# A change to a kernel

A Trainium2 kernel in raw Bass for eight cores. Each change is traced through the code before it is run; then its result is given, and at the end why.

## The inputs

From the reference program:

~~~python
kernel_name = 'mk_seq_preln_d1_jaxref_1024_f5beac'
def setup_inputs(seed: int = 0):
    np.random.seed(seed)
    _w = jnp.asarray
    def _L0_attn_setup():
        import jax, jax.numpy as jnp
        import numpy as np
        HEADS = 16
        key = jax.random.key(seed)
        k0, k1, k2, k3 = jax.random.split(key, 4)
        B, S, E, D = (4, 2048, 1024, 64)
        return {'x': jax.random.normal(k0, (B, S, E), dtype=jnp.float32), 'Wq': jax.random.normal(k1, (E, D), dtype=jnp.float32) * E ** (-0.5), 'Wk': jax.random.normal(k2, (E, D), dtype=jnp.float32) * E ** (-0.5), 'Wv': jax.random.normal(k3, (E, D), dtype=jnp.float32) * E ** (-0.5)}
    _L0_attn_in = _L0_attn_setup()
    def _L0_ffn_setup():
        import jax, jax.numpy as jnp
        import numpy as np
        DIM = 1024
        def _reference_tuple_inner(x, W_r, W_k, W_v, mu_r, mu_k):
            B, T, C = x.shape
            x_prev = jnp.concatenate([jnp.zeros((B, 1, C), x.dtype), x[:, :-1, :]], axis=1)
            xr = mu_r * x + (1.0 - mu_r) * x_prev
            xk = mu_k * x + (1.0 - mu_k) * x_prev
            r = jax.nn.sigmoid(jnp.einsum('btc,dc->btd', xr, W_r))
            k = jnp.einsum('btc,dc->btd', xk, W_k)
            k_act = jnp.square(jax.nn.relu(k))
            out = r * jnp.einsum('btc,dc->btd', k_act, W_v)
            new_state = x[:, -1, :]
            return (out, new_state)
        key = jax.random.key(seed)
        ks = jax.random.split(key, 6)
        B, T, C = (8, 2048, DIM)
        x = jax.random.normal(ks[0], (B, T, C), dtype=jnp.float32)
        s = 1.0 / np.sqrt(C)
        W_r = jax.random.uniform(ks[1], (C, C), jnp.float32, -s, s)
        W_k = jax.random.uniform(ks[2], (C, C), jnp.float32, -s, s)
        W_v = jax.random.uniform(ks[3], (C, C), jnp.float32, -s, s)
        mu_r = jax.random.uniform(ks[4], (C,), jnp.float32)
        mu_k = jax.random.uniform(ks[5], (C,), jnp.float32)
        return {'x': x, 'W_r': W_r, 'W_k': W_k, 'W_v': W_v, 'mu_r': mu_r, 'mu_k': mu_k}
    _L0_ffn_in = _L0_ffn_setup()
    _d = {
        "L0_attn_x": _L0_attn_in["x"],
        "L0_attn_Wq": _L0_attn_in["Wq"],
        "L0_attn_Wk": _L0_attn_in["Wk"],
        "L0_attn_Wv": _L0_attn_in["Wv"],
        "L0_ffn_W_r": _L0_ffn_in["W_r"],
        "L0_ffn_W_k": _L0_ffn_in["W_k"],
        "L0_ffn_W_v": _L0_ffn_in["W_v"],
        "L0_ffn_mu_r": _L0_ffn_in["mu_r"],
        "L0_ffn_mu_k": _L0_ffn_in["mu_k"],
    }
    _x0 = _d["L0_attn_x"]
    _d["L0_attn_x"] = jax.random.normal(jax.random.fold_in(jax.random.key(seed), 1), (4, 4096, 1024), dtype=_x0.dtype)
    del _x0
    return _d
~~~

## The kernel

This version passes the check below. Parts that the changes do not touch are left out, as marked.

~~~python
import numpy as np
from contextlib import ExitStack
import concourse.bass as bass
import concourse.mybir as mybir
from concourse.bass_utils import run_bass_kernel_spmd
F32 = mybir.dt.float32
BF16 = mybir.dt.bfloat16
AF = mybir.ActivationFunctionType
ALU = mybir.AluOpType
AX = mybir.AxisListType
S = 4096
C = 1024
D = 64
CT = 8
KT = 32
TT = 32
TOWN = 16
EPS = 1e-5
RC = 1.0 / C
NX = [1, 1, 1, 1, 2, 2, 4, 4, 4, 4, 4, 4]
NB = 64
T_PIECE = 30
T_TR = 25
T_MX = 40
T_EXP = {512: 77, 1024: 110}
T_FILL = {512: 25, 1024: 40}
FBLK = [1, 2, 3, 0]
LN2SEQ = [3] + list(range(4, 16)) + [0, 1, 2]
LN2OUT = list(range(16))
_PROGRAM_CACHE = {}
def t_after(i, h):
    if i % 4 == 3 and h == 2:
        return (i - 3) // 2
    if i % 4 == 1 and h == 0 and i > 5:
        return (i - 3) // 2
    return None
def unit_counts(groups):
    units = [u for g in groups for u in g]
    ends = [sum(len(g) for g in groups[:n + 1]) for n in range(len(groups))]
    after = {}
# ... lines 41 to 43 left out
    for i in range(4, TT):
        for h in range(4):
            credit += T_PIECE
            if t_after(i, h) is not None:
                credit += T_TR
            if h == 2 and i % 4 == 1 and i > 5:
# ... lines 50 to 88 left out
def build_program():
    nc = bass.Bass("TRN2", target_bir_lowering=False)
    x_in = nc.dram_tensor("x_in", [2048, C], F32, kind="ExternalInput").ap()
    xt_in = nc.dram_tensor("xt_in", [TT, 128, C], F32, kind="ExternalInput").ap()
    wqkv_in = nc.dram_tensor("wqkv_in", [128, CT * 192], F32, kind="ExternalInput").ap()
    wr_in = nc.dram_tensor("wr_in", [128, 8 * C], F32, kind="ExternalInput").ap()
    wk_in = nc.dram_tensor("wk_in", [128, 8 * C], F32, kind="ExternalInput").ap()
    wv2_in = nc.dram_tensor("wv2_in", [128, 8 * C], F32, kind="ExternalInput").ap()
    mu_in = nc.dram_tensor("mu_in", [128, 16], F32, kind="ExternalInput").ap()
    xh_in = nc.dram_tensor("xh_in", [128, 8], F32, kind="ExternalInput").ap()
    hmask_in = nc.dram_tensor("hmask_in", [128, 1], F32, kind="ExternalInput").ap()
    id_in = nc.dram_tensor("id_in", [128, 128], F32, kind="ExternalInput").ap()
    y_out = nc.dram_tensor("y_out", [2048, C], F32, kind="ExternalOutput").ap()
    groups = unit_order()
    units = [u for g in groups for u in g]
    NU = len(units)
# ... lines 105 to 111 left out
    for n, g in enumerate(groups):
        for u in g:
# ... lines 114 to 120 left out
            if u[1] == 3072:
                halo_unit[u[0]] = e_
            cnt += 2 if u[2] == 1024 else 1
            ps_after.append(cnt)
    mx_first = {}
# ... lines 126 to 134 left out
    for u in range(NU):
        if u >= NF2:
            f_of.append((u - NF2 + 2) % 3)
            f_off.append(0)
            continue
        if units[u][2] == 1024:
            bank += bank % 2
# ... lines 142 to 162 left out
    with ctx:
        identf = e(nc.sbuf_tensor("identf", [128, 128], F32))
        identb = e(nc.sbuf_tensor("identb", [128, 128], BF16))
        identc = e(nc.sbuf_tensor("identc", [128, 128], BF16))
        onesb = e(nc.sbuf_tensor("onesb", [128, 128], BF16))
        wmean = e(nc.sbuf_tensor("wmean", [128, 192], F32))
        gj = e(nc.sbuf_tensor("gj", [128, 2, 128], BF16))
        mu = e(nc.sbuf_tensor("mu", [128, 16], F32))
        hmask = e(nc.sbuf_tensor("hmask", [128, 1], F32))
        xh = e(nc.sbuf_tensor("xh", [128, 8], F32))
        onesf = e(nc.sbuf_tensor("onesf", [128, 128], F32))
        mhalf = e(nc.sbuf_tensor("mhalf", [128, 2], F32))
        dumb = e(nc.sbuf_tensor("dumb", [128, 4], F32))
        nmean = e(nc.sbuf_tensor("nmean", [128, TT], F32))
        ssq = e(nc.sbuf_tensor("ssq", [128, TT], F32))
        vpe = e(nc.sbuf_tensor("vpe", [128, TT], F32))
        rstd = e(nc.sbuf_tensor("rstd", [128, TT], F32))
        so = e(nc.sbuf_tensor("so", [128, TOWN], F32))
        sp = e(nc.sbuf_tensor("sp", [128, TOWN], F32))
        nmean2 = e(nc.sbuf_tensor("nmean2", [128, TOWN], F32))
        vpe2 = e(nc.sbuf_tensor("vpe2", [128, TOWN], F32))
        rstd2 = e(nc.sbuf_tensor("rstd2", [128, TOWN], F32))
        nmr2 = e(nc.sbuf_tensor("nmr2", [128, TOWN], F32))
        negm = e(nc.sbuf_tensor("negm", [128, KT], F32))
        ellp = e(nc.sbuf_tensor("ellp", [128, KT * 8], F32))
        ell = e(nc.sbuf_tensor("ell", [128, KT], F32))
        rell = e(nc.sbuf_tensor("rell", [128, KT], F32))
        hx = e(nc.sbuf_tensor("hx", [128, 16], F32))
        hs = e(nc.sbuf_tensor("hs", [128, 8], F32))
        hz = e(nc.sbuf_tensor("hz", [128, 8], F32))
        junkL = e(nc.sbuf_tensor("junkL", [128, 3, 1024 + KT], BF16))
        def opens(cms):
            return [cm.__enter__() for cm in cms]
        def closes(cms):
            for cm in reversed(cms):
                cm.__exit__(None, None, None)
        wc_cm = [nc.sbuf_tensor("wqkvc", [128, CT, 194], BF16)]
        wqkvc, = opens(wc_cm)
        closes(wc_cm)
        vs = e(nc.sbuf_tensor("vs", [128, KT * D], BF16))
        xf_cm = [nc.sbuf_tensor("xf", [128, TOWN, D], F32)]
        xf, = [e(cm) for cm in xf_cm]
        p0_cm = [nc.sbuf_tensor("P0", [128, 16, 2048], BF16)]
        P0, = opens(p0_cm)
        closes(p0_cm)
        w_cm = [nc.sbuf_tensor("wqkvf", [128, CT, 192], F32),
                nc.sbuf_tensor("wqkvb", [128, CT, 192], BF16)]
        wqkvf, wqkvb = opens(w_cm)
        closes(w_cm)
        x1_cm = [nc.sbuf_tensor("x1", [128, TOWN, C], F32)]
        x1, = [e(cm) for cm in x1_cm]
        r1a_cm = [nc.sbuf_tensor("xT", [128, TT, CT, 128], BF16)]
        xT, = opens(r1a_cm)
        closes(r1a_cm)
        r1b_cm = [nc.sbuf_tensor("wr", [128, 8, C], BF16),
                  nc.sbuf_tensor("wk", [128, 8, C], BF16),
                  nc.sbuf_tensor("wv2", [128, 8, C], BF16),
                  nc.sbuf_tensor("z1T", [128, 8, 1040], BF16)]
        wr, wk, wv2, z1T = [e(cm) for cm in r1b_cm]
        fold_cm = [nc.sbuf_tensor("fold", [128, 896], F32),
                   nc.sbuf_tensor("qq", [128, 4, 2, 128], BF16),
                   nc.sbuf_tensor("vt", [128, KT, D], BF16)]
        fold, qq, vt = opens(fold_cm)
        closes(fold_cm)
        r1c_cm = [nc.sbuf_tensor("xr", [128, 8, 512], BF16),
                  nc.sbuf_tensor("z1", [128, 2, C], BF16),
                  nc.sbuf_tensor("z1k", [128, C], BF16),
                  nc.sbuf_tensor("fill1", [128, 448], F32)]
        xr, z1, z1k, _f1 = [e(cm) for cm in r1c_cm]
        r2a_cm = [nc.sbuf_tensor("qk", [128, 2, S], BF16),
                  nc.sbuf_tensor("Prot", [128, 4, 2048], BF16),
                  nc.sbuf_tensor("junk", [128, 3, 1024], BF16)]
        qk, Prot, junk = opens(r2a_cm)
        closes(r2a_cm)
        qk1, qk2 = qk[:, 0, :], qk[:, 1, :]
        r2b_cm = [nc.sbuf_tensor("dxk", [128, 2, 8, 512], BF16),
                  nc.sbuf_tensor("rr", [128, 4, C], BF16),
                  nc.sbuf_tensor("ka", [128, 8, 512], BF16),
                  nc.sbuf_tensor("tmp", [128, C], F32),
                  nc.sbuf_tensor("out_tok", [128, TOWN, D], F32),
                  nc.sbuf_tensor("rl", [128, 2, 1024], BF16)]
# ... lines 244 to 246 left out
        F = [e(nc.psum_tensor(f"F{i}", [128, 1024], F32)) for i in range(2)]
        tx_cm = [nc.psum_tensor(f"tx{i}", [128, 8, 128], BF16) for i in range(2)]
        tx = opens(tx_cm)
        closes(tx_cm)
        pj_cm = [nc.psum_tensor(f"pj{i}", [128, 512], F32) for i in range(4)]
        pj = opens(pj_cm)
        closes(pj_cm)
        mt_cm = [nc.psum_tensor(f"mt{i}", [128, 2, 512], BF16) for i in range(4)]
        mt = opens(mt_cm)
        closes(mt_cm)
        F.append(e(nc.psum_tensor("F2", [128, 1024], F32)))
        tb_cm = [nc.psum_tensor(f"tb{i}", [128, 8, 128], BF16) for i in range(2)]
        tb = opens(tb_cm)
        closes(tb_cm)
        tf_cm = [nc.psum_tensor(f"tf{i}", [128, 512], F32) for i in range(2)]
        tf = opens(tf_cm)
        closes(tf_cm)
        mxp = pj[3]
        mxt = mt[3][:, :, 0:256]
        acc = e(nc.psum_tensor("acc", [128, TOWN, D], F32))
        sem = lambda name: e(nc.semaphore(name))
        D_ID = sem("D_ID")
        D_W = sem("D_W")
        D_C = sem("D_C")
        D_XT = [sem(f"D_XT{s}") for s in range(len(NX))]
        D_R = [sem(f"D_R{t}") for t in range(TOWN)]
        D_WR = sem("D_WR")
        D_WK = sem("D_WK")
        D_WV2 = sem("D_WV2")
        D_T2 = [sem(f"D_T2{i}") for i in range(2)]
        D_Y = sem("D_Y")
        V_C = sem("V_C")
        P_CS = sem("P_CS")
        V_W = sem("V_W")
        P_PR = sem("P_PR")
        V_ST = sem("V_ST")
        G_ST = sem("G_ST")
        V_E = sem("V_E")
        V_V = sem("V_V")
        P_T = sem("P_T")
        V_T = sem("V_T")
        P_MX = sem("P_MX")
        V_MX = sem("V_MX")
        P_S = sem("P_S")
        A_EXP = sem("A_EXP")
        V_VS = sem("V_VS")
        P_O = sem("P_O")
        A_TOK = sem("A_TOK")
        G_XF = sem("G_XF")
        V_X1 = sem("V_X1")
        V_ST2 = sem("V_ST2")
        R_ST2 = sem("R_ST2")
        V_NM = sem("V_NM")
        A_SD = sem("A_SD")
        A_Z1 = sem("A_Z1")
        P_T2 = sem("P_T2")
        V_T2 = sem("V_T2")
        A_T2 = sem("A_T2")
        G_C0 = sem("G_C0")
        V_D = sem("V_D")
        V_XR = sem("V_XR")
        V_XK = sem("V_XK")
        P_R = sem("P_R")
        A_SIG = sem("A_SIG")
        P_K = sem("P_K")
        A_RL = sem("A_RL")
        A_KA = sem("A_KA")
        P_F = sem("P_F")
        V_TMP = sem("V_TMP")
        V_Y = sem("V_Y")
        P_H = sem("P_H")
        V_H = sem("V_H")
        G_H = sem("G_H")
        block = e(nc.Block())
        def own_p(kt):
            return P0[:, kt, :] if kt < 16 else Prot[:, kt % 4, :]
        xt_of = [n for n, w in enumerate(NX) for _ in range(w)]
        xt_at = [sum(NX[:n]) for n in range(len(NX))]
        def vkt(kt):
            return vt[:, kt, :]
        c_blk = lambda q: 16 + 512 * (FBLK[q] % 2)
        xr_n = lambda q, j: 8 + j if q == 0 else 2 * q + 10 + j // 2
        xk_n = lambda q: 8 + q
        LN2GRP = [(3, 8), (8, 16), (0, 3)]
        ln2_grp = lambda t_: 0 if 3 <= t_ < 8 else 1 if t_ >= 8 else 2
        x1_n = lambda q, j: 2 + 4 * q + j
        NP2 = 3
        X1SEQ = [1, 0, 2, 3, 4]
        vx1_n = lambda s: (X1SEQ.index(s) if s < 5 else s) + 1
        LASTCS = [slice(0, 512), slice(512, 768), slice(768, 1024)]
        last_f = lambda cs: tf[0][:, 0:256] if cs.start == 768 else f_unit("V", 3, 3)[:, cs]
        FSEQ = []
        for q in range(4):
            FSEQ += [(kind, q, i) for kind in "RKV" for i in range(4)]
        f_at = {p: i for i, p in enumerate(FSEQ)}
        f_unit = lambda *p: F[f_at[p] % 3]
        t2_n = lambda s: 16 * ((s - NP2) // 2 + 1)
        @block.sync
        def _(sy):
            sy.dma_start(out=wqkvf[:, :, :].rearrange("p a b -> p (a b)"),
                         in_=wqkv_in).then_inc(D_W, 16)
            sy.dma_start(out=identf[:, :], in_=id_in).then_inc(D_ID, 16)
            sy.dma_start(out=mu[:, :], in_=mu_in).then_inc(D_C, 16)
            sy.dma_start(out=hmask[:, :], in_=hmask_in).then_inc(D_C, 16)
            sy.dma_start(out=xh[:, :], in_=xh_in).then_inc(D_C, 16)
            for t_ in range(TOWN):
                sy.wait_ge(P_O, out_pos[t_] + 1)
                sy.dma_start(out=x1[:, t_, :],
                             in_=x_in[t_ * 128:(t_ + 1) * 128, :]).then_inc(D_R[t_], 16)
            for s in range(NP2, 5):
                c0 = 16 + 128 * (LN2SEQ[s] % 8)
                sy.wait_ge(A_Z1, s + 1)
                sy.dma_start_transpose(out=z1T[:, :, c0:c0 + 128],
                                       in_=z1[:, s % 2, :]).then_inc(D_T2[s % 2], 16)
            for q in range(4):
                if q < 3:
                    for j in range(4):
                        s = x1_n(q + 1, j) - 1
                        t_ = LN2SEQ[s] if s < 16 else 3
                        c0 = 16 + 128 * (t_ % 8)
                        if s < 16:
                            sy.wait_ge(A_Z1, s + 1)
                        else:
                            sy.wait_ge(D_T2[s % 2], t2_n(s - 2))
                        if q >= 1:
                            sy.wait_ge(V_XK, xk_n(q - 1))
                        sy.dma_start_transpose(
                            out=z1T[:, :, c0:c0 + 128],
                            in_=z1[:, s % 2, :] if s < 16 else z1k[:, :]
                            ).then_inc(D_T2[s % 2], 16)
                for j in range(4):
                    t_ = 4 * FBLK[q] + j
                    for h, cs in enumerate(LASTCS if 4 * q + j == 15 else [slice(0, C)]):
                        sy.wait_ge(V_Y, 4 * q + j + 1 + h)
                        sy.dma_start(out=y_out[t_ * 128:(t_ + 1) * 128, cs],
                                     in_=x1[:, t_, cs]).then_inc(D_Y, 16)
            sy.wait_ge(D_Y, 16 * (TOWN + 2))
        @block.gpsimd
        def _(g):
            for n, w in enumerate(NX):
                i = xt_at[n]
                g.dma_start(out=xT[:, i:i + w, :, :].rearrange("p n a b -> p n (a b)"),
                            in_=xt_in[i:i + w].rearrange("n p c -> p n c")).then_inc(D_XT[n], 16)
            g.wait_ge(V_C, 1)
            for i in range(TT):
                g.wait_ge(V_ST, 3 * i + 3)
                g.tensor_tensor(rstd[:, i:i + 1], vpe[:, i:i + 1], mhalf[:, 0:1],
                                ALU.pow).then_inc(G_ST, 1)
            g.wait_ge(P_PR, TT)
            g.dma_start(out=wr[:, :, :].rearrange("p a b -> p (a b)"),
                        in_=wr_in).then_inc(D_WR, 16)
            for t_ in range(TOWN):
                g.wait_ge(D_R[t_], 16)
                n = 4 * t_
                g.tensor_tensor(fold[:, 0:512], x1[:, t_, 0:512], x1[:, t_, 512:1024],
                                ALU.add).then_inc(G_XF, 1)
                g.wait_ge(G_XF, n + 1)
                g.tensor_tensor(fold[:, 512:768], fold[:, 0:256], fold[:, 256:512],
                                ALU.add).then_inc(G_XF, 1)
                g.wait_ge(G_XF, n + 2)
                g.tensor_tensor(fold[:, 768:896], fold[:, 512:640], fold[:, 640:768],
                                ALU.add).then_inc(G_XF, 1)
                g.wait_ge(G_XF, n + 3)
                g.tensor_tensor(xf[:, t_, :], fold[:, 768:832], fold[:, 832:896],
                                ALU.add).then_inc(G_XF, 1)
                if t_ == 4:
                    g.dma_start(out=wk[:, :, :].rearrange("p a b -> p (a b)"),
                                in_=wk_in).then_inc(D_WK, 16)
                if t_ == 8:
                    g.dma_start(out=wv2[:, :, :].rearrange("p a b -> p (a b)"),
                                in_=wv2_in).then_inc(D_WV2, 16)
            for i in (1, 2):
                a, b = LN2GRP[i]
                g.wait_ge(V_ST2, 7 * i + 6)
                g.wait_ge(R_ST2, i)
                g.tensor_tensor(rstd2[:, a:b], vpe2[:, a:b],
                                bass.AP(mhalf, 0, [[2, 128], [0, b - a]]),
                                ALU.pow).then_inc(R_ST2, 1)
            g.wait_ge(D_T2[0], t2_n(4))
            g.wait_ge(V_XK, xk_n(0))
            g.tensor_copy(z1T[:, :, 15:16], z1T[:, :, 1039:1040]).then_inc(G_C0, 1)
            g.wait_ge(V_H, 7)
            g.tensor_tensor(hs[:, 4:5], hs[:, 3:4], mhalf[:, 0:1], ALU.pow).then_inc(G_H, 1)
        @block.vector
        def _(v):
            v.memset(mhalf[:, :], -0.5).then_inc(V_C, 1)
            v.memset(onesb[:, :], 1.0).then_inc(V_C, 1)
            v.memset(dumb[:, :], 0.0).then_inc(V_C, 1)
            v.memset(onesf[:, :], 1.0).then_inc(V_C, 1)
            v.memset(wqkvc[:, :, 192:194], 1.0).then_inc(V_W, 1)
            v.wait_ge(D_ID, 16)
            v.tensor_copy(identb[:, :], identf[:, :]).then_inc(V_C, 1)
            v.tensor_scalar(identc[:, :], identf[:, :], RC, None, ALU.mult).then_inc(V_C, 1)
            v.wait_ge(D_W, 16)
            for h in range(2):
                v.tensor_copy(wqkvb[:, 4 * h:4 * h + 4, :],
                              wqkvf[:, 4 * h:4 * h + 4, :]).then_inc(V_W, 1)
            v.wait_ge(P_CS, 1)
            v.tensor_scalar(wmean[:, :], mxp[:, 0:192], RC, None, ALU.mult).then_inc(V_W, 1)
            v.wait_ge(V_W, 4)
            for h in range(2):
                v.tensor_tensor(wqkvc[:, 4 * h:4 * h + 4, 0:192], wqkvf[:, 4 * h:4 * h + 4, :],
                                bass.AP(wmean, 0, [[192, 128], [0, 4], [1, 192]]),
                                ALU.subtract).then_inc(V_W, 1)
            def stats(i):
                b = pj[i % 3]
                v.wait_ge(P_PR, i + 1)
                v.tensor_scalar(nmean[:, i:i + 1], b[:, 192:193], -RC, None,
                                ALU.mult).then_inc(V_ST, 1)
                v.scalar_tensor_tensor(gj[:, i % 2, :], b[:, 256:384], EPS * C, identc[:, :],
                                       ALU.add, ALU.mult,
                                       accum_out=ssq[:, i:i + 1]).then_inc(V_ST, 1)
                v.wait_ge(V_ST, 3 * i + 2)
                v.scalar_tensor_tensor(vpe[:, i:i + 1], nmean[:, i:i + 1], nmean[:, i:i + 1],
                                       ssq[:, i:i + 1], ALU.mult, ALU.subtract,
                                       reverse1=True).then_inc(V_ST, 1)
            def qkv_evac(i):
                v.wait_ge(G_ST, i + 1)
                if i >= 4:
                    v.wait_ge(P_T, i // 2 - 1)
                v.tensor_scalar(qq[:, i % 4, :, :],
                                bass.AP(pj[i % 3], 0, [[512, 128], [0, 2], [1, 128]]),
                                rstd[:, i:i + 1], None, ALU.mult).then_inc(V_E, 1)
                v.tensor_scalar(vt[:, i, :], pj[i % 3][:, 128:192], rstd[:, i:i + 1], None,
                                ALU.mult).then_inc(V_V, 1)
            def t_evac(p):
                v.wait_ge(P_T, p + 1)
                v.tensor_copy(qk[:, :, 256 * p:256 * p + 256],
                              mxt[:, :, :]).then_inc(V_T, 1)
            def mx(n):
                v.wait_ge(P_MX, n + 1)
                v.reduce_max(negm[:, 4 * n:4 * n + 4],
                             mxp[:, :].rearrange("p (a b) -> p a b", b=128),
                             axis=AX.X, negate=True).then_inc(V_MX, 1)
# ... lines 481 to 499 left out
            for kt in range(KT):
# ... lines 501 to 506 left out
                v.tensor_scalar(vs[:, kt * D:(kt + 1) * D], vkt(kt),
                                rell[:, kt:kt + 1], None, ALU.mult).then_inc(V_VS, 1)
            def ln2_x1(s):
                t_ = LN2SEQ[s]
                v.wait_ge(D_R[t_], 16)
                v.wait_ge(G_XF, 4 * t_ + 4)
                v.tensor_tensor(
                    x1[:, t_, :], x1[:, t_, :],
                    bass.AP(out_tok, t_ * D, [[TOWN * D, 128], [0, 16], [1, D]]),
                    ALU.add).then_inc(V_X1, 1)
            def ln2_stats(i):
# ... lines 518 to 525 left out
                v.scalar_tensor_tensor(w, xf[:, a:b, :], 0.125, o,
                                       ALU.mult, ALU.add).then_inc(V_ST2, 1)
                v.wait_ge(V_ST2, n + 1)
                v.scalar_tensor_tensor(od, bass.AP(so, a, [[TOWN, 128], [1, b - a], [0, D]]),
                                       -1.0 / D, o, ALU.mult, ALU.add).then_inc(V_ST2, 1)
                v.wait_ge(V_ST2, n + 3)
                v.tensor_tensor(w, w, od, ALU.mult).then_inc(V_ST2, 1)
                v.wait_ge(V_ST2, n + 4)
                v.reduce_sum(sp[:, a:b], w, axis=AX.X).then_inc(V_ST2, 1)
                v.wait_ge(V_ST2, n + 5)
                v.scalar_tensor_tensor(vpe2[:, a:b], sp[:, a:b], 1.0 / D, vpe[:, a:b],
                                       ALU.mult, ALU.add).then_inc(V_ST2, 1)
                v.scalar_tensor_tensor(nmean2[:, a:b], so[:, a:b], -1.0 / D, nmean[:, a:b],
                                       ALU.mult, ALU.add).then_inc(V_ST2, 1)
            def ln2_shift(i):
                a, b = LN2GRP[i]
                if i == 0:
                    v.wait_ge(A_SD, 1)
                    v.reciprocal(rstd2[:, a:b], vpe2[:, a:b]).then_inc(R_ST2, 1)
                v.wait_ge(V_ST2, 7 * i + 7)
                v.wait_ge(R_ST2, i + 1)
                v.tensor_tensor(nmr2[:, a:b], nmean2[:, a:b], rstd2[:, a:b],
                                ALU.mult).then_inc(V_NM, 1)
            def mix_d(c0, w, o, q, n_d):
                v.tensor_tensor(dxk[:, q % 2, :, o:o + w], z1T[:, :, c0:c0 + w],
                                z1T[:, :, c0 - 1:c0 + w - 1], ALU.subtract).then_inc(V_D, 1)
                v.wait_ge(V_D, n_d)
            def mix_r(c0, w, o, q):
                for ct in range(CT):
                    ins = v.scalar_tensor_tensor(
                        xr[:, ct, o:o + w], dxk[:, q % 2, ct, o:o + w], mu[:, ct:ct + 1],
                        z1T[:, ct, c0 - 1:c0 + w - 1], ALU.mult, ALU.add)
                    if ct == CT - 1 or q == 0 and o == 0:
                        ins.then_inc(V_XR, 1)
            def mix_k(q):
                c0 = c_blk(q)
                v.wait_ge(V_XR, xr_n(q, 3))
                for ct in range(CT):
                    ins = v.scalar_tensor_tensor(
                        dxk[:, q % 2, ct, :], dxk[:, q % 2, ct, :], mu[:, 8 + ct:9 + ct],
                        z1T[:, ct, c0 - 1:c0 + 511], ALU.mult, ALU.add)
                    if ct == CT - 1 or q == 0:
                        ins.then_inc(V_XK, 1)
            def mix_half(q, h):
                c0 = c_blk(q) + 256 * h
                for s in (x1_n(q, 2 * h) - 1, x1_n(q, 2 * h + 1) - 1):
                    v.wait_ge(D_T2[s % 2], t2_n(s))
                mix_d(c0, 256, 256 * h, q, 3 + 2 * q + h)
                v.wait_ge(P_R, 4 * (q - 1) + 2 * h + 2)
                mix_r(c0, 256, 256 * h, q)
            def result(q, j):
# ... lines 577 to 581 left out
                if 4 * q + j < 15:
                    v.tensor_tensor(tmp[:, :], f_unit("V", q, j)[:, :], rr[:, j, :],
                                    ALU.mult).then_inc(V_TMP, 1)
                    v.wait_ge(V_TMP, 4 * q + j + 1)
                    v.tensor_tensor(x1[:, t_, :], x1[:, t_, :], tmp[:, :],
                                    ALU.add).then_inc(V_Y, 1)
                else:
                    for h, cs in enumerate(LASTCS):
                        v.wait_ge(P_F, 16 + h)
                        v.tensor_tensor(tmp[:, cs], last_f(cs), rr[:, j, cs],
                                        ALU.mult).then_inc(V_TMP, 1)
                        v.wait_ge(V_TMP, 16 + h)
                        v.tensor_tensor(x1[:, t_, cs], x1[:, t_, cs], tmp[:, cs],
# ... lines 595 to 623 left out
            for q in range(4):
                mix_k(q)
                if q == 1:
# ... lines 627 to 631 left out
                    v.wait_ge(V_H, 4)
                    v.tensor_scalar(hs[:, 5:7], hs[:, 0:2], RC, None,
                                    ALU.mult).then_inc(V_H, 1)
                    v.wait_ge(V_H, 5)
                    v.tensor_tensor(hs[:, 2:3], hs[:, 5:6], hs[:, 5:6],
                                    ALU.mult).then_inc(V_H, 1)
                    v.wait_ge(V_H, 6)
                    v.scalar_tensor_tensor(hs[:, 3:4], hs[:, 6:7], EPS, hs[:, 2:3],
                                           ALU.add, ALU.subtract).then_inc(V_H, 1)
                if q == 0:
                    v.wait_ge(V_H, 1)
                    v.tensor_scalar(hx[:, 0:8], xh[:, :], hs[:, 7:8], None,
                                    ALU.add).then_inc(V_H, 1)
                    v.wait_ge(V_H, 2)
                    v.tensor_tensor(hx[:, 8:16], hx[:, 0:8], hx[:, 0:8],
                                    ALU.mult).then_inc(V_H, 1)
                    v.wait_ge(A_TOK, 3)
                    ln2_stats(1)
# ... lines 650 to 659 left out
                if q == 2:
# ... lines 661 to 663 left out
                    v.tensor_scalar(hz[:, :], hx[:, 0:8], hs[:, 5:6], hs[:, 4:5],
                                    ALU.subtract, ALU.mult).then_inc(V_H, 1)
                    v.wait_ge(V_H, 8)
                    v.tensor_scalar(z1T[:, :, 15], hz[:, :], hmask[:, 0:1], None,
                                    ALU.mult).then_inc(V_H, 1)
                    v.wait_ge(V_H, 9)
                if q < 3:
# ... lines 671 to 675 left out
                    if q == 0:
                        result(q, 0)
                        result(q, 1)
                        result(q, 2)
                    mix_half(q + 1, 1)
                for j in range(0 if q else 3, 4):
                    result(q, j)
        @block.tensor
        def _(t):
            ident = identb[:, :]
            def gram(i, a=0, b=CT, first=True):
                for ct in range(a, b):
                    t.matmul(pj[i % 3][:, 256:384], xT[:, i, ct, :], xT[:, i, ct, :],
                             start=(first and ct == 0), stop=(ct == CT - 1),
                             skip_group_check=True)
            def proj(i, a=0, b=CT):
                for ct in range(a, b):
                    if i == 0 and ct % 4 == 0:
                        t.wait_ge(V_W, 5 + ct // 4)
                    ins = t.matmul(pj[i % 3][:, 0:193], xT[:, i, ct, :], wqkvc[:, ct, 0:193],
                                   start=False, stop=(ct == CT - 1), skip_group_check=True)
                if b == CT:
                    ins.then_inc(P_PR, 1)
            def PR(i, h):
                if h == 0:
                    t.wait_ge(D_XT[xt_of[i]], 16)
                    if i >= 3:
                        t.wait_ge(V_V, i - 2)
                gram(i, 2 * h, 2 * h + 2)
                proj(i, 2 * h, 2 * h + 2)
            def T(p):
                t.wait_ge(V_E, 2 * p + 2)
                if p >= 1:
                    t.wait_ge(V_T, p)
                if p >= 2 and p % 2 == 0:
                    t.wait_ge(V_MX, p // 2)
                for j in range(2):
                    i = 2 * p + j
                    o = slice(128 * j, 128 * j + 128)
                    slot = qq[:, i % 4, :, :].rearrange("p a b -> p (a b)")
                    t.transpose(mxt[:, 0, o], slot[:, 0:128], ident)
                    ins = t.transpose(mxt[:, 1, o], slot[:, 64:192], ident)
                ins.then_inc(P_T, 1)
            def MX(n):
                h = slice(64, 128)
                t.wait_ge(V_T, 2 * n + 2)
                for a in range(4):
                    kt = 4 * n + a
                    ins = t.matmul(mxp[:, a * 128:(a + 1) * 128],
                                   qk1[h, kt * 128:(kt + 1) * 128], qk2[h, 0:512:4],
                                   start=True, stop=True, skip_group_check=True,
                                   tile_position=(64, 0))
                ins.then_inc(P_MX, 1)
# ... lines 729 to 749 left out
            def out_mm(kt):
                t.wait_ge(V_VS, 3 * kt + 3)
                for i, t_ in enumerate(LN2OUT):
                    ins = t.matmul(acc[:, t_, :], own_p(kt)[:, t_ * 128:(t_ + 1) * 128],
                                   vs[:, kt * D:(kt + 1) * D],
                                   start=(kt == out_seq[0] and i % 8 == 0), stop=(kt == KT - 1),
                                   skip_group_check=True)
                    if i == 15 or kt == KT - 1 and i == 7:
                        ins.then_inc(P_O, 1)
            begun = 0
            def scores(n):
                nonlocal begun
                for _ in range(n):
                    fill(begun)
                    begun += 1
            def warm_up(n):
                for _ in range(n):
                    t.matmul(F[0][:, 0:128], onesb[:, :], onesb[:, :], start=True, stop=True,
                             skip_group_check=True)
            t.wait_ge(V_C, 2)
            warm_up(40)
            for ct in range(CT):
                if ct % 4 == 0:
                    t.wait_ge(V_W, 2 + ct // 4)
                ins = t.matmul(mxp[:, 0:192], onesb[:, :], wqkvb[:, ct, :], start=(ct == 0),
                               stop=(ct == CT - 1), skip_group_check=True)
            ins.then_inc(P_CS, 1)
            warm_up(12)
            t.wait_ge(D_XT[0], 16)
            gram(0)
            t.wait_ge(D_XT[1], 16)
            gram(1)
            proj(0)
            proj(1)
            t.wait_ge(V_C, 5)
            for i in range(2, 4):
                for h in range(4):
                    PR(i, h)
                    if t_after(i, h) is not None:
                        T(t_after(i, h))
            warm_up(12)
            T(1)
            warm_up(6)
            MX(0)
            for i in range(4, TT):
                for h in range(4):
                    PR(i, h)
                    if t_after(i, h) is not None:
                        T(t_after(i, h))
                    if h == 2 and i % 4 == 1 and i > 5:
                        MX((i - 5) // 4)
                    scores(n_after[i, h])
            T(15)
            scores(1)
            MX(7)
            scores(NB - begun)
            t.wait_ge(V_MX, 8)
            for u_ in range(NB, NU):
# ... lines 808 to 823 left out
            def T2(s, n, to):
                t.wait_ge(A_Z1, n)
                for ct in range(CT):
                    src = (z1k[:, ct * 128:(ct + 1) * 128] if s == 0
                           else z1[:, s % 2, ct * 128:(ct + 1) * 128])
                    ins = t.transpose(to[:, ct, :], src, ident)
                ins.then_inc(P_T2, 1)
            def f_free(*p):
                if f_at[p] >= 3:
                    kind, q, i = FSEQ[f_at[p] - 3]
                    if kind == "R":
                        t.wait_ge(A_SIG, 4 * q + i + 1)
                    elif kind == "K":
                        t.wait_ge(A_RL, 4 * q + i + 1)
                    else:
                        t.wait_ge(V_TMP, 4 * q + i + 1)
            def R(q, j):
                if q == 0 and j == 0:
                    t.wait_ge(D_WR, 16)
                    t.wait_ge(V_H, 1)
                else:
                    t.wait_ge(V_XR, xr_n(q, j))
                f_free("R", q, j)
                f = f_unit("R", q, j)
                for ct in range(CT):
                    if q == 0 and j == 0:
                        t.wait_ge(V_XR, ct + 1)
                    for hh in range(2):
                        ins = t.matmul(f[:, hh * 512:(hh + 1) * 512],
                                       xr[:, ct, j * 128:(j + 1) * 128],
                                       wr[:, ct, hh * 512:(hh + 1) * 512],
                                       start=(ct == 0), stop=(ct == CT - 1),
                                       skip_group_check=True)
                ins.then_inc(P_R, 1)
            def K(q, k_):
                if q == 0 and k_ == 0:
                    t.wait_ge(D_WK, 16)
                else:
                    t.wait_ge(V_XK, xk_n(q) if q else 8)
                f_free("K", q, k_)
                f = f_unit("K", q, k_)
                for dd in range(2):
                    dt = 2 * k_ + dd
                    for ct in range(CT):
                        if q == 0 and k_ == 0 and dd == 0:
                            t.wait_ge(V_XK, ct + 1)
                        ins = t.matmul(f[:, dd * 512:(dd + 1) * 512],
                                       wk[:, ct, dt * 128:(dt + 1) * 128],
                                       dxk[:, q % 2, ct, :],
                                       start=(ct == 0), stop=(ct == CT - 1),
                                       skip_group_check=True)
                ins.then_inc(P_K, 1)
            def V(q, j):
# ... lines 877 to 880 left out
                if 4 * q + j == 15:
                    for cs in LASTCS:
                        for dt in range(CT):
                            ins = t.matmul(last_f(cs), ka[:, dt, j * 128:(j + 1) * 128],
                                           wv2[:, dt, cs],
                                           start=(dt == 0),
                                           stop=(dt == CT - 1), skip_group_check=True)
                        ins.then_inc(P_F, 1)
                    return
                for i in range(16):
# ... lines 891 to 893 left out
                    ins = t.matmul(f[:, hh * 512:(hh + 1) * 512],
                                   ka[:, dt, j * 128:(j + 1) * 128],
                                   wv2[:, dt, hh * 512:(hh + 1) * 512],
                                   start=(dt == 0), stop=(dt == CT - 1),
                                   skip_group_check=True)
                ins.then_inc(P_F, 1)
            def warm(n):
                for i in range(n):
                    t.matmul(F[1][:, 0:512], ident, qk2[:, 0:512], start=True, stop=True,
                             skip_group_check=True)
            warm(11)
            T2(1, 1, tx[1])
            warm(1)
            T2(0, 2, tx[0])
            warm(2)
            t.wait_ge(A_TOK, 3)
            T2(2, 3, tb[0])
            warm(1)
            for q in range(4):
                for j in range(4):
                    R(q, j)
                for k_ in range(4):
                    K(q, k_)
                for j in range(4):
                    V(q, j)
                if q == 0:
                    t.wait_ge(V_C, 2)
                    t.wait_ge(V_H, 3)
                    t.matmul(tf[1][:, 0:16], onesf[:, :], hx[:, :], start=True, stop=True,
                             skip_group_check=True).then_inc(P_H, 1)
        @block.scalar
        def _(sc):
            sc.wait_ge(V_C, 3)
            sc.activation(dumb[:, 1:2], dumb[:, 0:1], AF.Exp)
            def exps(u_):
                kt, i0, w = units[u_]
                if u_ in mx_first:
                    sc.wait_ge(V_MX, mx_first[u_])
                if i0 == 0 and kt >= 20:
                    sc.wait_ge(P_O, out_pos[kt - 4] + 1)
                if i0 < 2048:
                    dst = own_p(kt)[:, i0:i0 + w]
                elif i0 == 2048:
                    dst = junk[:, u_ % 3, :]
                else:
                    dst = junkL[:, u_ % 3, 31 - kt:31 - kt + 1024]
                sc.wait_ge(P_S, ps_after[u_])
                sc.activation(dst, F[f_of[u_]][:, f_off[u_]:f_off[u_] + w], AF.Exp, bias=negm[:, kt:kt + 1],
                              accum_out=ellp[:, ell_col[u_]:ell_col[u_] + 1]
                              ).then_inc(A_EXP, 1)
            for u_ in range(NU):
                exps(u_)
            sc.activation(dumb[:, 2:3], dumb[:, 0:1], AF.Sqrt)
            sc.wait_ge(P_O, KT)
            sc.activation(out_tok[:, 3:8, :], acc[:, 3:8, :], AF.Copy).then_inc(A_TOK, 1)
            sc.wait_ge(P_O, KT + 1)
            sc.activation(out_tok[:, 8:16, :], acc[:, 8:16, :], AF.Copy).then_inc(A_TOK, 1)
            sc.activation(out_tok[:, 0:3, :], acc[:, 0:3, :], AF.Copy).then_inc(A_TOK, 1)
            def ln2_apply(s):
                t_ = LN2SEQ[s]
# ... lines 954 to 959 left out
                elif s > 4:
                    sc.wait_ge(D_T2[s % 2], t2_n(s - 2))
                sc.activation(z1k[:, :] if s == 0 else z1[:, s % 2, :], x1[:, t_, :],
                              AF.Identity,
                              bias=nmr2[:, t_:t_ + 1],
                              scale=rstd2[:, t_:t_ + 1]).then_inc(A_Z1, 1)
            def sig(q, j):
                sc.wait_ge(P_R, 4 * q + j + 1)
                if q >= 1:
                    sc.wait_ge(V_TMP, 4 * (q - 1) + j + 1)
                sc.activation(rr[:, j, :], f_unit("R", q, j)[:, :], AF.Sigmoid).then_inc(A_SIG, 1)
            def relu_sq(q, k_):
                sc.wait_ge(P_K, 4 * q + k_ + 1)
                sc.activation(rl[:, k_ % 2, :], f_unit("K", q, k_)[:, :], AF.Relu).then_inc(A_RL, 1)
                if q >= 1 and k_ == 0:
                    sc.wait_ge(P_F, 4 * q)
                sc.wait_ge(A_RL, 4 * q + k_ + 1)
                sc.activation(ka[:, 2 * k_:2 * k_ + 2, :].rearrange("p a b -> p (a b)"),
                              rl[:, k_ % 2, :], AF.Square).then_inc(A_KA, 1)
# ... lines 979 to 983 left out
            sc.activation(z1T[:, :, c_blk(0):c_blk(0) + 128], tx[1][:, :, :],
                          AF.Copy).then_inc(A_T2, 1)
            ln2_apply(2)
            ln2_apply(3)
            sc.wait_ge(P_T2, 3)
            sc.activation(z1T[:, :, c_blk(0) + 128:c_blk(0) + 256], tb[0][:, :, :],
                          AF.Copy).then_inc(A_T2, 1)
            ln2_apply(4)
            sc.activation(dumb[:, 3:4], dumb[:, 0:1], AF.Sigmoid)
            for q in range(4):
                for j in range(4):
                    sig(q, j)
                nx = [x1_n(q + 1, j) - 1 for j in range(4)] if q < 3 else []
                if q == 0:
                    relu_sq(q, 0)
# ... lines 999 to 1004 left out
                    ln2_apply(nx[3])
                    continue
                if nx:
                    ln2_apply(nx[0])
# ... lines 1009 to 1019 left out
def kernel(L0_attn_x, L0_attn_Wq, L0_attn_Wk, L0_attn_Wv,
# ... lines 1021 to 1030 left out
    def rows(w):
        n = w.shape[1]
        return np.ascontiguousarray(w.reshape(8, 128, n).transpose(1, 0, 2).reshape(128, 8 * n))
# ... lines 1034 to 1042 left out
    for c in range(8):
# ... lines 1044 to 1047 left out
        xt = np.ascontiguousarray(
            xp.reshape(TT, 128, CT, 128).transpose(0, 3, 2, 1)).reshape(TT, 128, C)
        in_maps.append({
            "x_in": np.ascontiguousarray(own), "xt_in": xt,
            "wqkv_in": wqkv,
            "wr_in": wr, "wk_in": wk, "wv2_in": wv2,
# ... lines 1054 to 1065 left out
~~~

## The check

Each version is built for the chip and then run in the instruction-level simulator with its race detector on. The run must end, and the outputs must be finite and agree with the reference within bounds. A version can fail by a data race, a semaphore race, a deadlock, NaN or inf, wrong values, a read of memory that it has not written, or a refusal by the build. The simulator fills memory that was never written with NaN and refuses most reads of bytes that still belong to an earlier tile.

## Change 1, to the kernel above

~~~diff
--- before.py
+++ after.py
@@ -206,8 +206,9 @@
         P0, = opens(p0_cm)
         closes(p0_cm)
         w_cm = [nc.sbuf_tensor("wqkvf", [128, CT, 192], F32),
-                nc.sbuf_tensor("wqkvb", [128, CT, 192], BF16)]
-        wqkvf, wqkvb = opens(w_cm)
+                nc.sbuf_tensor("wqkvb", [128, CT, 192], BF16),
+                nc.sbuf_tensor("x0f", [128, 4, C], F32)]
+        wqkvf, wqkvb, x0f = opens(w_cm)
         closes(w_cm)
         x1_cm = [nc.sbuf_tensor("x1", [128, TOWN, C], F32)]
         x1, = [e(cm) for cm in x1_cm]
@@ -275,6 +276,7 @@
         D_WV2 = sem("D_WV2")
         D_T2 = [sem(f"D_T2{i}") for i in range(2)]
         D_Y = sem("D_Y")
+        A_CX = sem("A_CX")
         V_C = sem("V_C")
         P_CS = sem("P_CS")
         V_W = sem("V_W")
@@ -345,7 +347,11 @@
         def _(sy):
             sy.dma_start(out=wqkvf[:, :, :].rearrange("p a b -> p (a b)"),
                          in_=wqkv_in).then_inc(D_W, 16)
+            for i in range(2):
+                sy.dma_start(out=x0f[:, i, :], in_=xt_in[i]).then_inc(D_XT[i], 16)
             sy.dma_start(out=identf[:, :], in_=id_in).then_inc(D_ID, 16)
+            for i in range(2, 4):
+                sy.dma_start(out=x0f[:, i, :], in_=xt_in[i]).then_inc(D_XT[i], 16)
             sy.dma_start(out=mu[:, :], in_=mu_in).then_inc(D_C, 16)
             sy.dma_start(out=hmask[:, :], in_=hmask_in).then_inc(D_C, 16)
             sy.dma_start(out=xh[:, :], in_=xh_in).then_inc(D_C, 16)
@@ -383,7 +389,10 @@
             sy.wait_ge(D_Y, 16 * (TOWN + 2))
         @block.gpsimd
         def _(g):
+            g.wait_ge(D_W, 16)
             for n, w in enumerate(NX):
+                if n < 4:
+                    continue
                 i = xt_at[n]
                 g.dma_start(out=xT[:, i:i + w, :, :].rearrange("p n a b -> p n (a b)"),
                             in_=xt_in[i:i + w].rearrange("n p c -> p n c")).then_inc(D_XT[n], 16)
@@ -434,9 +443,6 @@
             v.memset(dumb[:, :], 0.0).then_inc(V_C, 1)
             v.memset(onesf[:, :], 1.0).then_inc(V_C, 1)
             v.memset(wqkvc[:, :, 192:194], 1.0).then_inc(V_W, 1)
-            v.wait_ge(D_ID, 16)
-            v.tensor_copy(identb[:, :], identf[:, :]).then_inc(V_C, 1)
-            v.tensor_scalar(identc[:, :], identf[:, :], RC, None, ALU.mult).then_inc(V_C, 1)
             v.wait_ge(D_W, 16)
             for h in range(2):
                 v.tensor_copy(wqkvb[:, 4 * h:4 * h + 4, :],
@@ -448,6 +454,9 @@
                 v.tensor_tensor(wqkvc[:, 4 * h:4 * h + 4, 0:192], wqkvf[:, 4 * h:4 * h + 4, :],
                                 bass.AP(wmean, 0, [[192, 128], [0, 4], [1, 192]]),
                                 ALU.subtract).then_inc(V_W, 1)
+            v.wait_ge(D_ID, 16)
+            v.tensor_copy(identb[:, :], identf[:, :]).then_inc(V_C, 1)
+            v.tensor_scalar(identc[:, :], identf[:, :], RC, None, ALU.mult).then_inc(V_C, 1)
             def stats(i):
                 b = pj[i % 3]
                 v.wait_ge(P_PR, i + 1)
@@ -698,7 +707,10 @@
                     ins.then_inc(P_PR, 1)
             def PR(i, h):
                 if h == 0:
-                    t.wait_ge(D_XT[xt_of[i]], 16)
+                    if i < 4:
+                        t.wait_ge(A_CX, i + 1)
+                    else:
+                        t.wait_ge(D_XT[xt_of[i]], 16)
                     if i >= 3:
                         t.wait_ge(V_V, i - 2)
                 gram(i, 2 * h, 2 * h + 2)
@@ -775,11 +787,11 @@
                                stop=(ct == CT - 1), skip_group_check=True)
             ins.then_inc(P_CS, 1)
             warm_up(12)
-            t.wait_ge(D_XT[0], 16)
+            t.wait_ge(A_CX, 1)
             gram(0)
-            t.wait_ge(D_XT[1], 16)
+            proj(0)
+            t.wait_ge(A_CX, 2)
             gram(1)
-            proj(0)
             proj(1)
             t.wait_ge(V_C, 5)
             for i in range(2, 4):
@@ -925,6 +937,10 @@
         def _(sc):
             sc.wait_ge(V_C, 3)
             sc.activation(dumb[:, 1:2], dumb[:, 0:1], AF.Exp)
+            for i in range(4):
+                sc.wait_ge(D_XT[i], 16)
+                sc.activation(xT[:, i, :, :].rearrange("p a b -> p (a b)"), x0f[:, i, :],
+                              AF.Copy).then_inc(A_CX, 1)
             def exps(u_):
                 kt, i0, w = units[u_]
                 if u_ in mx_first:
~~~

### Trace

1. Hunks in order.
 - `w_cm` gains `x0f` [128, 4, 1024] F32, 16384 bytes a partition, closed again before `x1` opens.
 - A new semaphore `A_CX`.
 - Sync: four loads of `xt_in[i]` into `x0f[:, i, :]`, each adding 16 to `D_XT[i]`, around the `identf` load.
 - GpSimd: `g.wait_ge(D_W, 16)`, and loads 0 to 3 are skipped.
 - Vector: the `D_ID` wait and the writes of `identb` and `identc` move behind the two `wqkvc` subtractions.
 - Tensor: `PR(2)`, `PR(3)`, `gram(0)`, `gram(1)` wait on `A_CX`; `proj(0)` moves ahead of `gram(1)`.
 - Scalar: four Copy activations from `x0f[:, i, :]` into `xT[:, i]`, each adding 1 to `A_CX`.

2. Placement of `x0f`. `P0` is opened and closed first (16·2048·2 = 65536 bytes), then `wqkvf` (6144), `wqkvb` (3072) and `x0f` (16384) start at the same base and end at 25600. `x1` then takes 65536 bytes there. No growth of the total follows. `x0f` shares bytes 9216 to 25599 with `P0` rows 2 to 6 and with `x1`.

3. Does an early exp overwrite `x0f` before its copy has read it? `exps` runs `sc.wait_ge(P_S, ps_after[u_])`. Scores are first issued in the loop `for i in range(4, TT)`, which follows `PR(3, 0)` and its `A_CX` ≥ 4. So every P_S increment comes after all four copies completed. The body of `fill` is left out, but its calls through `scores` are printed and all sit after that point. The `x1` loads wait on `P_O`, later still. This overlap is closed by `t.wait_ge(A_CX, i + 1)`.

4. New loads. `x0f[:, i, :]` is [128, 1024] F32 and `xt_in[i]` is [128, 1024] F32: no cast, so the Sync queue is legal. The casting loads for n ≥ 4 stay on GpSimd, as the Trainium skill requires in its page on DMA bandwidth and descriptors. NX[0..3] are all 1, so `xt_of[i]` = i there, and each of `D_XT[0..3]` has exactly one incrementing DMA. Scalar waits for the full 16 before copying.

5. New Scalar operands: input [128, 1024] F32 in SBUF, output [128, 1024] BF16 in SBUF, Copy. Both are legal, and sizes agree (CT·128 = 1024). `xT[:, i]` for i < 4 has only this writer before the first matmul; GpSimd writes slices 4 and up, disjoint. `wr` reuses that space only after `g.wait_ge(P_PR, TT)`, which follows all readers.

6. Reordered matmuls. `gram(0)` starts `pj[0]` with `start` at ct = 0, clearing its bank; `proj(0)` then writes columns 0 to 192 without start, overwriting where bits are clear. `gram(1)` uses `pj[1]`, another tensor. `proj(0)` waits `V_W` ≥ 5 and 6; the V_W increments are memset 1, copies 2 and 3, wmean 4, subtractions 5 and 6. The values match.

7. Deadlock check. Scalar needs V_C 3 and the loads; Vector needs P_CS, which needs V_W 3 from earlier Vector work; P_PR(0) needs A_CX 1 and V_W 6. `D_ID` depends on a Sync load with nothing before it that waits. The PE `V_C` 5 comes after `proj(1)`, while Vector reaches V_C 5 needing only V_W work and `D_ID`. There is no cycle. GpSimd's wait on `D_W` is met by the first Sync DMA.

8. Moved writes and their readers. V_C still counts mhalf 1, onesb 2, dumb 3, onesf 4, identb 5, identc 6. Readers of `identb` on the PE: `t.wait_ge(V_C, 5)` precedes `T`, so those are covered.

9. Readers of `identc`: `stats(i)` on Vector, `v.scalar_tensor_tensor(gj[:, i % 2, :], b[:, 256:384], EPS * C, identc[:, :], ...)`. What orders this read after the write? Before the change, the write was followed on Vector by the `wqkvb` copies (V_W 2, 3), then `v.wait_ge(P_CS, 1)`, which the PE raises only after V_W 3, and then `v.wait_ge(V_W, 4)`. Those waits were met by instructions behind the `identc` write, so the read was ordered.

10. After the change the write of `identc` (V_C 6) is the last Vector instruction before the definitions. In `stats(0)` the wait is `v.wait_ge(P_PR, 1)`. P_PR 1 comes from `proj(0)`, whose waits are A_CX 1, V_W 5 and V_W 6. V_W 6 belongs to the subtraction in front of `identb`, so it says nothing about `identc`. Next comes the `nmean` op, which does not touch `identc`, then the read. `v.wait_ge(V_ST, 3 * i + 2)` stands only after the read. No wait on V_C 6 appears in the printed Vector code.

11. Does Vector queue order close it? The Trainium skill, on VectorE, states that the pipeline drain does not make a same-engine read after write safe, and that a compiler treats such a pair as needing a semaphore. It also says one intervening op removed the stale read in its measurement, and `nmean` is such an op, with `proj(0)` likely giving more time. That speaks for correct bytes, but gives no semaphore order.

12. How does the kernel treat such pairs elsewhere? In `ln2_stats`, `w` is computed, then `v.wait_ge(V_ST2, n + 1)` precedes the op reading `so`. Later waits n + 3 and n + 5 place `w` at n + 2 and `od` at n + 3, so n + 1 is an op with `w` in between. An explicit self-wait is thus present despite an intervening op; `v.wait_ge(V_W, 4)` before reading `wmean` and `v.wait_ge(V_TMP, ...)` follow the same habit. The `identc` read now lacks one.

13. Later trips. For i = 1, P_PR 2 precedes the PE's `V_C` wait. For i = 2, the PE waited V_C 5, which is `identb`, not `identc` at 6. The order of the `stats` calls lies in lines 481 to 499, left out; the wait inside `stats` itself is printed and precedes each read.

14. Weighing. Staging buffer, cast, PSUM groups and counts all hold. The remaining fault is the unordered write and read of `identc` on Vector, present on every schedule as a missing edge, though the timing probably yields the right values. The forecast is that the race detector reports it; what could save the version is a detector that accepts in-order Vector execution for this pair, or an unseen wait.

Verdict before the run: it fails with a data race (chance of passing: 27 in 100).

### Result

The version failed with a data race.

~~~text
RaceCondition: Single-core race (core 0)
READ(identc) without proper synchronization with prior op WRITE(identc) which is DVE instruction #12, but this READ is only synchronized with DVE instructions through #10.
Prior Instruction I-396 : DVE TensorScalarPtr out=[dt.bfloat16@identc_set:[[128, 128], [1, 128]]] in=[dt.float32@identf_set:[[128, 128], [1, 128]], 0.0009765625] op0=AluOpType.mult reverse0=False op1=AluOpType.bypass reverse1=False apply_transpose=False is_tensor_scalar_addr=False is_scalar_tensor_tensor=False is_tensor_tensor_scan=False negate_second_output=False  update:S[V_C]++1
Current Instruction I-399 : DVE TensorScalarPtr out=[dt.bfloat16@gj_set:[[256, 128], [1, 128]], dt.float32@ssq_set:[[32, 128], [1, 1]]] in=[dt.float32@pj0_set+256:[[512, 128], [1, 128]], 0.01024, dt.bfloat16@identc_set:[[128, 128], [1, 128]]] op0=AluOpType.add reverse0=False op1=AluOpType.mult reverse1=False apply_transpose=False is_tensor_scalar_addr=False is_scalar_tensor_tensor=True is_tensor_tensor_scan=False negate_second_output=False  update:S[V_ST]++1
~~~

## Trying a fix

Steps 9, 10 and 14 found this. DVE #12 is the `identc` write (`V_C` 6); I-399 is the `gj` read in `stats(0)`, and #10 is the second `wqkvc` subtraction, `V_W` 6. A wait for `V_C` 6 behind the write covers every `stats` call.

~~~diff
--- before.py
+++ after.py
@@ -458,4 +458,5 @@
             v.tensor_copy(identb[:, :], identf[:, :]).then_inc(V_C, 1)
             v.tensor_scalar(identc[:, :], identf[:, :], RC, None, ALU.mult).then_inc(V_C, 1)
+            v.wait_ge(V_C, 6)
             def stats(i):
                 b = pj[i % 3]
~~~

The six `V_C` increments are four memsets, `identb` and `identc`, so the wait can be met by Vector work already issued and orders all later `identc` reads. It adds no bytes and no cycle. What remains is a second fault that the first one hid: the reuse of the `x0f` bytes by exps, which the `A_CX` and `P_S` chain appears to order, or something in left-out lines. Chance of passing: 88 in 100.

The patched version passed the check.

The run confirms that `v.wait_ge(V_C, 6)` supplies the missing order, and that the `x0f` bytes and `A_CX` counts raise no report in this check; the patched version was not run on a chip. The patch cures the fault and keeps the whole change.

## Why change 1 failed

The deciding rule, from the message and the VectorE page of the Trainium skill: queue order on VectorE does not order a read after a write.

Before the change the `identc` write stood ahead of the `wqkvb` copies. `v.wait_ge(P_CS, 1)`, met only after `V_W` 3, and `v.wait_ge(V_W, 4)` waited on later Vector work, so they covered it.

On a chip, likely no harm: the page measured that one intervening DVE op removes the stale read, and the `nmean` op intervenes. That is a measurement, not a guarantee, and this kernel was not run on a chip.

The trace in hindsight. Steps 9 and 10 decided it, and they hold against a recount of the Vector order and the increments.

The failing run settles two doubts of step 14: the detector does not accept in-order Vector execution for this pair, and no unseen wait covers it. Step 11's view that the bytes are probably right stays open: the report is about order and shows no stale value.

The pass of the patched version agrees with steps 2 to 7, which found the staging buffer, the counts and the PSUM groups sound. Step 12 partly infers from left-out lines of `ln2_stats`, and step 13 notes that the `stats` calls are left out; the finding rests on neither. Step 13 leaves out that `v.wait_ge(V_ST, 3 * i + 2)`, passed in `stats(0)`, waits on Vector work behind the `identc` write and so covers the later calls: only the first read lacked its order.

To carry over. When a write is moved later among the instructions of its engine, list every reader and check that a wait still covers the write at its new place; a semaphore raised by the instruction before it does not.
